# A change to a kernel

A Trainium2 kernel in Tile. Each change is traced through the code before it is run; then its result is given, and at the end why.

## The reference

~~~python
import numpy as np
import jax
import jax.numpy as jnp
def _softmax(x, axis=-1):
    return jax.nn.softmax(x, axis=axis)
def _gelu(x):
    return jax.nn.gelu(x, approximate=True)
def _silu(x):
    return jax.nn.silu(x)
def _sigmoid(x):
    return jax.nn.sigmoid(x)
def _layernorm(x, axis=-1, eps=1e-5):
    m = jnp.mean(x, axis=axis, keepdims=True)
    v = jnp.var(x, axis=axis, keepdims=True)
    return (x - m) / jnp.sqrt(v + eps)
def _scatter_add(tgt, idx, src, axis=0):
    return tgt.at[idx].add(src)
def _segment_sum(src, seg, n):
    return jax.ops.segment_sum(src, seg, n)
kernel_name = 'mk_adj_preln_d1_adj_1024_bb4573'
def setup_inputs(seed: int = 0):
    np.random.seed(seed)
    _w = jnp.asarray
    def _rec_inputs():
        import jax
        import jax.numpy as jnp
        _gk = jax.random.key(seed)
        x = -0.0002928 + 1 * jax.random.normal(jax.random.fold_in(_gk, 1), (2708, 1024), jnp.float32)
        _a = jax.random.bernoulli(jax.random.fold_in(_gk, 2), 0.0014771, (2708, 2708))
        _af = _a.astype(jnp.float32)
        adj = _af
        return x, adj
    x, adj = _rec_inputs()
    def _L0_gnn_setup():
        import jax, jax.numpy as jnp
        import numpy as np
        import math
        SENT_DIM = 1024
        N_SENT = 4096
        key = jax.random.key(seed)
        ks = jax.random.split(key, 8)
        D = SENT_DIM
        s = 1.0 / math.sqrt(D)
        return {'sent_embed': jax.random.normal(ks[0], (N_SENT, D), dtype=jnp.float32), 'adj_tensor': jax.random.randint(ks[1], (N_SENT, N_SENT), 0, 2).astype(jnp.float32), 'W_q': jax.random.uniform(ks[2], (D, D), jnp.float32, -s, s), 'b_q': jax.random.uniform(ks[3], (D,), jnp.float32, -s, s), 'W_k': jax.random.uniform(ks[4], (D, D), jnp.float32, -s, s), 'b_k': jax.random.uniform(ks[5], (D,), jnp.float32, -s, s), 'W_v': jax.random.uniform(ks[6], (D, D), jnp.float32, -s, s), 'b_v': jax.random.uniform(ks[7], (D,), jnp.float32, -s, s)}
    _L0_gnn_all = _L0_gnn_setup()
    _L0_gnn_in = {k: v for k, v in _L0_gnn_all.items() if k in ('W_q', 'b_q', 'W_k', 'b_k', 'W_v', 'b_v', )}
    del _L0_gnn_all
    return {
        "x": x,
        "adj": adj,
        "L0_gnn_W_q": _L0_gnn_in["W_q"],
        "L0_gnn_b_q": _L0_gnn_in["b_q"],
        "L0_gnn_W_k": _L0_gnn_in["W_k"],
        "L0_gnn_b_k": _L0_gnn_in["b_k"],
        "L0_gnn_W_v": _L0_gnn_in["W_v"],
        "L0_gnn_b_v": _L0_gnn_in["b_v"],
    }
def reference(x, adj, L0_gnn_W_q, L0_gnn_b_q, L0_gnn_W_k, L0_gnn_b_k, L0_gnn_W_v, L0_gnn_b_v):
    import jax
    import jax.numpy as jnp
    def _L0_gnn_ref(sent_embed, adj_tensor, W_q, b_q, W_k, b_k, W_v, b_v):
        import jax, jax.numpy as jnp
        import numpy as np
        import math
        SENT_DIM = 1024
        N_SENT = 4096
        q = sent_embed @ W_q.T + b_q
        k = sent_embed @ W_k.T + b_k
        v = sent_embed @ W_v.T + b_v
        scale = 1.0 / math.sqrt(sent_embed.shape[-1])
        z = scale * (q @ k.T)
        spare_z = z * adj_tensor
        spare_z = jnp.where(spare_z == 0.0, jnp.asarray(-10000.0, spare_z.dtype), spare_z)
        attn = jax.nn.softmax(spare_z, axis=1)
        out = attn @ v
        return jax.nn.relu(out)
    h = jnp.maximum(_layernorm(x, axis=-1), 0.0)
    x = x + _L0_gnn_ref(h, adj, L0_gnn_W_q, L0_gnn_b_q, L0_gnn_W_k, L0_gnn_b_k, L0_gnn_W_v, L0_gnn_b_v)
    return x
~~~

## The kernel

This version passes the check below. Parts that the changes do not touch are left out, as marked.

~~~python
import math
from contextlib import ExitStack, nullcontext
import concourse.bass as bass
import concourse.tile as tile
from concourse import mybir
from concourse.masks import make_identity
from concourse._compat import with_exitstack
from concourse.expressions import smin
FT = mybir.dt.float32
U32 = mybir.dt.uint32
I32 = mybir.dt.int32
U16 = mybir.dt.uint16
AF = mybir.ActivationFunctionType
ALU = mybir.AluOpType
AX = mybir.AxisListType
P = 128
NB = 512
WQ = 1
EPS = 1e-5
MASKED = -10000.0
SLOTS = 16
PARTS = 4
RATE = 0.0014771
TW = 18
ROWS = 7
HIGH = 11
EMPTY = (8, 20)
EARLY = 9
SINGLE = 7
NONE = 1e-30
FAR = 20.0
WIDE = 8
def slot_counts(n, count):
    nodes = 2708
    pmf = [math.comb(nodes, k) * RATE**k * (1 - RATE) ** (nodes - k) for k in range(SLOTS + 1)]
    counts = []
    for t in range(count):
        k = 1
        while k < SLOTS:
            above = max(0.0, 1.0 - sum(pmf[: k + 1]))
            if n * above < 0.01 if t == 0 else n * above + 4 * math.sqrt(n * above * (1 - above)) <= t * P:
# ... lines 42 to 58 left out
):
    nc = tc.nc
    N, D = x.shape
    DC = D // P
    NH = D // NB
    scale = 1.0 / math.sqrt(D)
    tiles = [(t, min(P, N - t)) for t in range(0, N, P)]
    NT = len(tiles)
    FULL = N // P
    REST = N - FULL * P
    assert REST
    K = slot_counts(EARLY * P, EARLY) + slot_counts(N - EARLY * P, FULL - EARLY) + [0]
    PW = N // PARTS
# ... lines 72 to 74 left out
    const = ctx.enter_context(tc.tile_pool(name="const", bufs=1, side="left"))
    dram = ctx.enter_context(tc.tile_pool(name="dram", bufs=1, space=bass.MemoryType.DRAM))
    psum = ctx.enter_context(tc.tile_pool(name="psum", bufs=4, space=bass.MemoryType.PSUM))
    h_dram = dram.tile([N, D], FT, name="h_dram")
    q_dram = dram.tile([EARLY * P, D], FT, name="q_dram")
    q_late = dram.tile([(FULL - EARLY) * P, D], FT, name="q_late")
    u_dram = dram.tile([FULL * P, D], FT, name="u_dram")
    m_dram = dram.tile([2, 2, P, 4, NB], FT, name="m_dram")
    tv_dram = dram.tile([4, P, 4, NB], FT, name="tv_dram")
    c_dram = dram.tile([1, D], FT, name="c_dram")
    bp_dram = dram.tile([1, D], FT, name="bp_dram")
    parts = [(0, EARLY), (EARLY, NT)]
    tab_dram = dram.tile([N, TW], FT, name="tab_dram")
    tail_dram = dram.tile([1, D], FT, name="tail_dram")
    ident = const.tile([P, P], FT, name="ident")
    make_identity(nc, ident)
    eps = const.tile([P, 1], FT, name="eps")
    nc.gpsimd.memset(eps, EPS)
    ones = const.tile([P, P], FT, name="ones")
    nc.gpsimd.memset(ones, 1.0)
    before = const.tile([P, P], FT, name="before")
    nc.gpsimd.affine_select(before, ones, pattern=[[1, P]], compare_op=ALU.is_ge, fill=0.0,
                            base=-1, channel_multiplier=-1)
    bq_sb = const.tile([P, DC], FT, name="bq_sb")
    bk_sb = const.tile([P, DC], FT, name="bk_sb")
    bp_sb = const.tile([P, D], FT, name="bp_sb")
    bb_sb = const.tile([P, 1], FT, name="bb_sb")
    hsum = const.tile([P, D], FT, name="hsum")
    nc.gpsimd.memset(hsum, 0.0)
    keys = const.tile([P, NT, SLOTS], FT, name="keys")
    valid = keys
    nc.vector.memset(keys, 0.0)
    total = const.tile([P, NT], FT, name="total")
    nc.vector.memset(total, 0.0)
    tab = const.tile([P, NT, TW], FT, name="tab")
    ptab = tab
    deg = const.tile([P, NT], FT, name="deg")
    bad = const.tile([P, NT], FT, name="bad")
    cap = const.tile([P, NT], FT, name="cap")
    past = const.tile([P, NT], FT, name="past")
    zall = const.tile([P, NT, SLOTS], FT, name="zall")
    nc.vector.memset(zall, 1.0)
    some_edge = const.tile([P, NT], FT, name="some_edge")
# ... lines 118 to 120 left out
    large = const.tile([P, 2], FT, name="large")
    pos_i = const.tile([P, NT], U32, name="pos_i")
    rows_i = const.tile([P, NT], I32, name="rows_i")
# ... lines 124 to 128 left out
    ND = SLOTS + 2
    down_i = const.tile([P, ND], I32, name="down_i")
    nc.gpsimd.iota(down_i, pattern=[[-1, ND]], base=SLOTS, channel_multiplier=0)
    down = const.tile([P, ND], FT, name="down")
# ... lines 133 to 142 left out
    many = const.tile([P, 1], FT, name="many")
    flag = const.tile([P, 1], I32, name="flag")
    first_i = const.tile([P, PARTS, 8], I32, name="first_i")
    nc.gpsimd.iota(first_i, pattern=[[-PW, PARTS], [0, 8]], base=N, channel_multiplier=0)
    first = const.tile([P, PARTS, 8], FT, name="first")
    nc.vector.tensor_copy(first, first_i)
    ph = ExitStack()
    core = ph.enter_context(tc.tile_pool(name="core", bufs=1, side="right"))
    M = core.tile([P, 2, 2, 4, NB], FT, name="M")
    work = ph.enter_context(tc.tile_pool(name="work", bufs=3, side="right"))
    stat = ph.enter_context(tc.tile_pool(name="stat", bufs=4, side="right"))
    search = ExitStack()
    edge = search.enter_context(tc.tile_pool(name="edge", bufs=1, side="right"))
    adj_sb = []
    for i in range(3):
        adj_sb.append(edge.tile([P, PARTS, PW + 8], FT, name=f"adj{i}"))
        nc.vector.memset(adj_sb[i][:, :, PW:], 1.0)
    def row_tile(name):
        return work.tile([P, D], FT, tag="row", name=name, bufs=ROWS)
    def stats(group):
        G = len(group)
        mv = stat.tile([P, 4, 2], FT, tag="mv", name="mv")
        if tiles[group[-1]][1] < P:
            nc.vector.memset(mv, 1.0)
        xs = []
        for i, t in enumerate(group):
            t0, n = tiles[t]
            xt = row_tile(f"x_{t}")
            nc.sync.dma_start(xt[:n], x[t0:t0 + n, :])
            st = stat.tile([P, NH, 6], FT, tag="st", name="st")
            for s in range(NH):
                nc.vector.bn_stats(st[:n, s, :], xt[:n, s * NB:(s + 1) * NB])
            nc.vector.bn_aggr(mv[:n, i, :], st[:n].rearrange("p s k -> p (s k)"))
            xs.append(xt)
        normed.append((group, xs, mv))
    def root():
        group, xs, mv = normed.pop()
        G = len(group)
        mean, var = mv[:, :G, 0], mv[:, :G, 1]
        r = stat.tile([P, 5, 4], FT, tag="r", name="r")
# ... lines 183 to 188 left out
        nc.vector.scalar_tensor_tensor(r[:, 4, :G], mean, -1.0, r[:, 3, :G], op0=ALU.mult, op1=ALU.mult)
        normed.append((group, xs, r))
    def apply():
        group, xs, r = normed.pop(0)
        for i, t in enumerate(group):
            t0, n = tiles[t]
            xt = xs[i]
            nc.scalar.activation(xt[:n], xt[:n], AF.Relu, bias=r[:n, 4, i:i + 1], scale=r[:n, 3, i:i + 1])
            nc.gpsimd.dma_start(h_dram[t0:t0 + n, :], xt[:n])
            nc.vector.tensor_add(hsum[:n], hsum[:n], xt[:n])
    normed, adj_loads = [], []
    def follow(steps):
        for step in steps.split():
            if step == "a":
                apply()
            elif step == "r":
                root()
            elif step[0] == "s":
                lo, hi = step[1:].split("-")
                stats(range(int(lo), int(hi) + 1))
            else:
                adj_loads.append(edges(int(step[1:])))
    def edges(t):
# ... lines 212 to 214 left out
        sized = edge.tile([P, PARTS, PW], mybir.dt.uint8, tag="sized", name="sized")
        nc.scalar.activation(sized[:n], a[:n, :, :PW], AF.Abs, accum_out=total[:n, t:t + 1])
        at = stat.tile([P, PARTS, 8], U32, tag="at", name="at")
        for g in range(PARTS):
            nc.vector.max_index(at[:n, g, :], ones[:n, 0:8], a[:n, g, :])
        cand = stat.tile([P, PARTS, 8], FT, tag="cand", name="cand")
# ... lines 221 to 227 left out
    def half_turned(xt, s):
        pt = psum.tile([P, 4, P], FT, tag="tp", name="pt")
        for c in range(4):
            k = s * 4 + c
            nc.tensor.transpose(pt[:, c, :], xt[:, k * P:(k + 1) * P], ident)
        return pt
    def turned(xt, name):
        hT = work.tile([P, D], FT, tag="hT", name=f"T_{name}", bufs=2).rearrange("p (c q) -> p c q", q=P)
        for s in range(DC // 4):
            nc.scalar.copy(hT[:, s * 4:(s + 1) * 4, :], half_turned(xt, s))
        return hT
    def seeded(row):
        banks = []
        for h in range(NH):
            banks.append(psum.tile([P, NB], FT, tag="acc", name=f"ps{h}"))
            nc.scalar.copy(banks[h], row[:, h * NB:(h + 1) * NB])
        return banks
    def query(hT, banks, name, first=False, between=(), mid=None):
        q = work.tile([P, D], FT, tag="q", name=f"q_{name}", bufs=4)
        order = [(h, c) for h in range(NH) for c in range(DC)]
        if first:
            order.sort(key=lambda hc: hc[1] >= DC // 2)
        for h, c in order:
            if mid is not None and (h, c) == (1, 3):
                mid(mm)
            mm = nc.tensor.matmul(banks[h], hT[:, c, :], M[:, c // 4, h, c % 4, :], start=False,
                                  stop=(c == DC - 1), skip_group_check=True)
        for h in range(NH):
            if h < len(between):
                follow(between[h])
            nc.scalar.copy(q[:, h * NB:(h + 1) * NB], banks[h])
        return q
    ordered = ExitStack()
    ordered.enter_context(tc.manual_schedule(engines={mybir.EngineType.Activation}))
    with tc.tile_pool(name="w", bufs=1, side="left") as wp:
# ... lines 263 to 265 left out
        for o in range(DC):
            wq_sb.append(wp.tile([P, D], FT, name=f"wq{o}"))
            nc.sync.dma_start(wq_sb[o], wq_rows[o * P:(o + 1) * P, :])
            wk_sb.append(wp.tile([P, D], FT, name=f"wk{o}"))
            for part in (slice(0, NB), slice(NB, D)) if o == 0 else (slice(0, D),):
                nc.scalar.dma_start(wk_sb[o][:, part], wk_rows[o * P:(o + 1) * P, part])
        acc_c = work.tile([P, D], FT, tag="q", name="acc_c", bufs=4)
        acc_b = work.tile([P, D], FT, tag="q", name="acc_b", bufs=4)
# ... lines 274 to 282 left out
        bb = stat.tile([P, DC], FT, tag="bb", name="bb", bufs=1)
        bbs = stat.tile([P, 1], FT, tag="bbs", name="bbs", bufs=1)
# ... lines 285 to 287 left out
        def part_of_m(half, g, tag, between=None, behind=None):
            cols = slice(half * NB, (half + 1) * NB)
            acc = [psum.tile([P, NB], FT, tag=tag, name=f"ps_m{g}{i}") for i in range(4)]
            for o in range(DC):
                for i in range(4):
                    c1 = g * 4 + i
                    lhs = wq_sb[o].rearrange("o (p c) -> o c p", c=DC)[:, c1, :]
                    nc.tensor.matmul(acc[i], lhs, wk_sb[o][:, cols], start=(o == 0), stop=(o == DC - 1))
                if o == DC // 2 and between is not None:
                    between()
            for i in range(4):
                dst = M[:, g, :, i, :].rearrange("q j (c p) -> q j c p", p=P)
                pw = P // NH
                if i == 2 and behind is not None:
                    behind()
                nc.scalar.activation(dst[:, :, :, half * pw:(half + 1) * pw],
                                     acc[i].rearrange("q (p j c) -> q j c p", j=2, c=4), AF.Copy, scale=scale)
        follow("s0-3 e0 r e1 a")
        part_of_m(0, 0, "acc")
        follow("s4-7 e2")
        part_of_m(0, 1, "tp")
        c_sb = row_tile("c_sb")
        for acc_v, dst in ((acc_c, c_sb), (acc_b, bp_sb)):
            for half in range(NH):
                ps = psum.tile([P, NB], FT, tag="acc", name="ps_v")
                nc.tensor.matmul(ps, ones, acc_v[:, half * NB:(half + 1) * NB], start=True, stop=True)
                pw = P // NH
                nc.scalar.copy(dst.rearrange("q (c p) -> q c p", c=DC)[:, :, half * pw:(half + 1) * pw],
                               ps.rearrange("q (p c) -> q c p", c=DC))
        ps = psum.tile([P, NB], FT, tag="tp", name="ps_b")
        nc.tensor.matmul(ps[:, 0:1], ones, bbs, start=True, stop=True)
        nc.scalar.copy(bb_sb, ps[:, 0:1])
        nc.sync.dma_start(c_dram, c_sb[0:1, :])
        nc.sync.dma_start(bp_dram, bp_sb[0:1, :])
        junk = work.tile([P, D], mybir.dt.uint8, tag="junk", name="junk_c", bufs=1)
        nc.vector.scalar_tensor_tensor(junk, c_sb, 1.0, c_sb, op0=ALU.mult, op1=ALU.mult, accum_out=large[:, 0:1])
        nc.vector.tensor_mul(large[:, 1:2], bb_sb, bb_sb)
        nc.vector.tensor_scalar(large[:, 0:1], large[:, 0:1], 250000.0 / D, None, op0=ALU.is_gt)
        nc.vector.tensor_scalar(large[:, 1:2], large[:, 1:2], 10000.0, None, op0=ALU.is_gt)
        follow("r e3 a e4 s8-11 e5 r e6 a s12-13 e7 r e8 a")
        part_of_m(1, 0, "tp")
        h_e = {}
        for t in range(2):
            h_e[t] = row_tile(f"h_e{t}")
            nc.sync.dma_start(h_e[t], h_dram[t * P:(t + 1) * P, :])
        follow("s14-15 e9 r e10 a")
        hT = {}
        def turn_first():
            hT[0] = turned(h_e[0], "e0")
        banks = []
        part_of_m(1, 1, "acc", turn_first, lambda: banks.extend(seeded(bp_sb)))
    low = ExitStack()
    tp = low.enter_context(tc.tile_pool(name="tp", bufs=1, side="left", reuse_waits="tile"))
    T = tp.tile([P, 4, 4, NB], FT, name="T")
    half = low.enter_context(tc.tile_pool(name="half", bufs=1, side="left", reuse_waits="tile"))
    def small(name):
        return half.tile([P, NB], FT, tag="half", name=name, bufs=14)
    def ts_of_m(*which):
        flat = M.rearrange("p i j c w -> p i j (c w)")
        t = T.rearrange("p k c w -> p k (c w)")
        for k in which:
            a, b = ((flat[:, 0, 1], flat[:, 0, 0]), (flat[:, 1, 1], t[:, 0]), (flat[:, 1, 1], flat[:, 0, 1]),
                    (flat[:, 1, 0], t[:, 1]))[k]
            nc.vector.tensor_sub(t[:, k], a, b)
    def gather(dst, src, t, w, n, skip=False):
        off = bass.IndirectOffsetOnAxis(ap=ptab.bitcast(U32)[:n, t, w:w + 1], axis=0)
        if skip:
            return nc.gpsimd.indirect_dma_start(out=dst, out_offset=None, in_=src, in_offset=off,
                                                bounds_check=N - 1, oob_is_err=False)
        return nc.gpsimd.indirect_dma_start(out=dst, out_offset=None, in_=src, in_offset=off)
    q_pairs = [(t, t + 1) for t in range(SINGLE, EARLY, 2)] + [(t, t + 1) for t in range(FULL - 2, EARLY - 1, -2)]
    rows_of = {}
    def first_rows(n):
        rows_of[n + 1] = [row_tile(f"qr_{t}") for t in q_pairs[n + 1]]
        for t, row in zip(q_pairs[n + 1], rows_of[n + 1]):
            last = gather(row, h_dram[:, :], t, SLOTS, P)
        return last
    def tiles_of(lo, hi):
        return list(enumerate(tiles))[lo:hi]
    def put(lo, hi):
        puts = []
        for t, (t0, n) in tiles_of(lo, hi):
            put = nc.gpsimd.indirect_dma_start(
                out=tab_dram[:, :], out_offset=bass.IndirectOffsetOnAxis(ap=pos_i[:n, t:t + 1], axis=0),
                in_=tab[:n, t, :], in_offset=None)
            for other in puts:
                tc.declare_no_dep(put.ins, other.ins, reason="rows of a permutation")
# ... lines 375 to 380 left out
        for load in loads:
            for put in puts:
                tc.add_manual_dep(load.ins, put.ins.name,
# ... lines 384 to 386 left out
    def sort():
        s1 = row_tile("sort")
        s2 = work.tile([P, D], FT, tag="q", name="hot", bufs=4)
        found = s1[:, 0:NT * SLOTS].rearrange("p (t s) -> p t s", s=SLOTS)
        nc.vector.tensor_scalar(found, keys, 0.0, None, op0=ALU.is_gt)
        nc.vector.tensor_reduce(deg, found, AX.X, ALU.add)
        nc.vector.tensor_copy(tab[:, :, SLOTS + 1:SLOTS + 2], deg.unsqueeze(2))
        nc.vector.tensor_tensor(bad, deg, total, op=ALU.not_equal)
        nc.vector.tensor_sub(deg, deg, past)
        nc.vector.tensor_scalar_max(deg, deg, -1.0)
        W = ND * NT
        hot = s2[:, 0:W]
        for lo, hi in parts:
            n = hi - lo
            nc.vector.tensor_tensor(hot[:, ND * lo:ND * hi].rearrange("p (d t) -> p d t", d=ND),
                                    deg[:, lo:hi].unsqueeze(1).to_broadcast([P, ND, n]),
                                    down.unsqueeze(2).to_broadcast([P, ND, n]), op=ALU.is_equal)
        ps_in = psum.tile([P, NB], FT, tag="tp", name="ps_in")
        nc.tensor.matmul(ps_in[:, :W], before, hot, start=True, stop=True)
        ps_all = psum.tile([P, NB], FT, tag="tp", name="ps_all")
        nc.tensor.matmul(ps_all[:, :W], ones, hot, start=True, stop=True)
        nc.vector.tensor_scalar(tab.bitcast(U32)[:, :, 0:SLOTS], keys, -1.0, float(N), op0=ALU.mult, op1=ALU.add)
        cnt = s1[:, 0:W]
        nc.vector.tensor_copy(cnt, ps_all[:, :W])
        run = s1[:, W:2 * W]
        nc.vector.tensor_tensor_scan(run, cnt, cnt, 0.0, op0=ALU.add, op1=ALU.max)
        nc.vector.tensor_sub(run, run, cnt)
        nc.vector.tensor_add(run, run, ps_in[:, :W])
        nc.vector.tensor_mul(run, run, hot)
        for lo, hi in parts:
            nc.vector.tensor_reduce(deg[:, lo:hi], run[:, ND * lo:ND * hi].rearrange("p (d t) -> p t d", d=ND),
                                    AX.X, ALU.add)
        placed = nc.vector.tensor_copy(pos_i, deg)
        put(EARLY, NT)
        with tc.issue_after(first_rows(0).ins):
            loaded = put(0, EARLY)
        with tc.issue_after(loaded.ins):
            first_rows(1)
        return placed
    behind = []
    def blocks(xa, xb):
        ops = {}
        def held(name, bank):
            ops[name] = small(name).rearrange("p (c q) -> p c q", q=P)
            nc.scalar.copy(ops[name], bank)
        def put(name, a, b, op):
            ops[name] = small(name).rearrange("p (c q) -> p c q", q=P)
            behind.append(nc.vector.tensor_tensor(ops[name], a, b, op=op))
        def upper():
            held("a11", half_turned(xa, 0))
            held("a12", half_turned(xa, 1))
        def lower():
            held("a22", half_turned(xb, 1))
            a21 = half_turned(xb, 0)
            put("s1", ops["a22"], a21, ALU.add)
            put("s3", ops["a11"], a21, ALU.subtract)
            put("s2", ops["s1"], ops["a11"], ALU.subtract)
            put("s4", ops["a12"], ops["s2"], ALU.subtract)
        return ops, upper, lower
    work_between = (("e11 s16-17 e12", "r e13 a"), ("e14 s18-19 e15", "r e16 a"), ("e17 s20-21 e18", "r e19 a"),
                    ("e20 e21", ""))
    in_t = T.rearrange("p k (a c) w -> p k a (c w)", a=2)
    rows_h = list(h_e.values()) + [in_t[:, k, a, :] for k in (2, 1, 3) for a in range(2)][:SINGLE - 2]
    placed = []
    def sort_here(mm):
        with tc.issue_after(mm.ins):
            placed.append(sort())
    for t in range(SINGLE):
        if t + 2 < SINGLE:
            nc.sync.dma_start(rows_h[t + 2], h_dram[(t + 2) * P:(t + 3) * P, :])
        if t + 1 < SINGLE:
            hT[t + 1] = turned(rows_h[t + 1], f"e{t + 1}")
        ahead_banks = seeded(bp_sb) if t + 1 < SINGLE else None
        if t == SINGLE - 1:
            ops_of = {0: blocks(*rows_of.pop(0))}
            for part in ops_of[0][1:]:
                part()
        q = query(hT.pop(t), banks, f"e{t}", first=(t == 0), between=work_between[t] if t < 4 else (),
                  mid=sort_here if t == 4 else None)
        nc.scalar.dma_start(q_dram[t * P:(t + 1) * P, :], q)
        banks = ahead_banks
        if t == 3:
            search.close()
            att = ph.enter_context(tc.tile_pool(name="att", bufs=1, side="right", reuse_waits="tile"))
            slots = []
            for i in range(HIGH):
                slots.append(att.tile([P, D], FT, name=f"g{i}"))
            for c in range(4):
                for k, (i, j) in enumerate(((0, 0), (0, 1), (1, 1), (1, 0))):
                    nc.sync.dma_start(slots[2 * c + k // 2][:, k % 2 * NB:(k % 2 + 1) * NB], wv[j][:, i * 4 + c, :])
            for i in range(8, HIGH):
                nc.gpsimd.memset(slots[i], 0.0)
        if t == 5:
            rows_of[0] = [row_tile(f"h_e{k}") for k in range(SINGLE, EARLY)]
            for k, row in enumerate(rows_of[0], SINGLE):
                nc.sync.dma_start(row, h_dram[k * P:(k + 1) * P, :])
            nc.sync.dma_start(m_dram[0, 1], M[:, 0, 1])
    assert len(adj_loads) == NT and not normed
    ordered.close()
    with tc.issue_after(placed[0].ins):
        ts_of_m(0, 2, 1, 3)
        for c in range(4):
            b11, b12 = slots[2 * c][:, :NB], slots[2 * c][:, NB:]
            b22, b21 = slots[2 * c + 1][:, :NB], slots[2 * c + 1][:, NB:]
# ... lines 491 to 493 left out
            nc.vector.tensor_sub(b21, b21, b22)
            for k, r in enumerate((b11, b22, b12, b21)):
                nc.sync.dma_start(tv_dram[k][:, c, :], r)
    nc.vector.tensor_sub(bp_sb[:, NB:], bp_sb[:, NB:], bp_sb[:, :NB])
    free = slots + [M.rearrange("p i j (a c) w -> p i j a (c w)", a=2)[:, 0, 1, a, :] for a in range(2)]
    wanted, g_of, tq = [], {}, {}
    def scatter(y, t, n):
        nc.gpsimd.indirect_dma_start(
            out=out, out_offset=bass.IndirectOffsetOnAxis(ap=ptab.bitcast(U32)[:n, t, SLOTS:SLOTS + 1], axis=0),
            in_=y[:n], in_offset=None)
    def fetch(t):
        assert t in formed
        tq[t] = work.tile([P, D], FT, tag="hT", name=f"pq_{t}", bufs=2)
        if t < EARLY:
            gather(tq[t], q_dram[:, :], t, SLOTS, P)
        else:
            nc.gpsimd.dma_start(tq[t], q_late[(t - EARLY) * P:(t - EARLY + 1) * P, :])
        g_of[t] = []
        wanted.extend((t, s) for s in range(K[t]))
    def fill():
        while wanted and free:
            t, s = wanted.pop(0)
            g = free.pop(0)
            gather(g, h_dram[:, :], t, s, P, skip=True)
            g_of[t].append(g)
    def chained(step):
        with tc.issue_after(chain[-1].ins):
            chain.append(step())
    def scores(t, then):
        k = K[t]
        at[t] = list(range(k))
        for s in range(k):
            fill()
            junk = work.tile([P, D], mybir.dt.uint8, tag="junk", name="junk2", bufs=1)
            chained(lambda: nc.vector.scalar_tensor_tensor(
                junk, g_of[t][s], 1.0, tq[t], op0=ALU.mult, op1=ALU.mult, accum_out=zall[:, t, s:s + 1]))
            if s < k - WIDE:
                free.append(g_of[t][s])
            yield 1.3
        tq.pop(t)
        if k > WIDE:
            g_of[t] = g_of[t][k - WIDE:]
            wanted.extend((t, s) for s in range(k - WIDE))
            at[t] = list(range(k - WIDE, k)) + list(range(k - WIDE))
        if then is not None:
            fetch(then)
        fill()
        w = stat.tile([P, SLOTS + 1], FT, tag="w", name=f"w_{t}")
        if t not in EMPTY:
            nc.scalar.activation(w[:, :k], zall[:, t, 0:k], AF.Exp)
        ws[t] = w
    def weights(t):
        k = K[t]
        z, ok = zall[:, t, 0:k], valid[:, t, 0:k]
        w = ws.pop(t)
        m = stat.tile([P, 4], FT, tag="m", name=f"m_{t}")
        coef = stat.tile([P, SLOTS], FT, tag="coef", name="coef")
        u = row_tile(f"u_{t}")
        if t in EMPTY:
            nc.vector.memset(w[:, 0:1], MASKED)
            nc.vector.tensor_scalar(coef[:, :k], ok, -1.0, -MASKED, op0=ALU.add, op1=ALU.mult)
            nc.vector.tensor_mul(w[:, 1:1 + k], z, ok)
            nc.vector.tensor_add(w[:, 1:1 + k], w[:, 1:1 + k], coef[:, :k])
            nc.vector.tensor_reduce(m[:, 0:1], w[:, 0:1 + k], AX.X, ALU.max, negate=True)
            nc.scalar.activation(w[:, 0:1 + k], w[:, 0:1 + k], AF.Exp, bias=m[:, 0:1], accum_out=m[:, 1:2])
            nc.vector.scalar_tensor_tensor(m[:, 2:3], w[:, 0:1], float(N - 1 - k), m[:, 1:2], op0=ALU.mult, op1=ALU.add)
# ... lines 560 to 571 left out
    def sums(t):
        u, coef = us.pop(t)
        for s in range(0 if t in EMPTY else 1, K[t]):
            fill()
            chained(lambda: nc.vector.scalar_tensor_tensor(
                u, g_of[t][s], coef[:, at[t][s]:at[t][s] + 1], u, op0=ALU.mult, op1=ALU.add))
            free.append(g_of[t][s])
            yield 1.3
        fill()
        g_of.pop(t)
        if near(t):
            held[t] = u
        else:
            nc.gpsimd.dma_start(u_dram[t * P:(t + 1) * P, :], u)
        done.add(t)
    def attention(order):
        fetch(order[0])
        with tc.issue_after(chain[-1].ins):
            for lo, hi in parts:
                nc.vector.tensor_scalar(valid[:, lo:hi], ptab.bitcast(U32)[:, lo:hi, 0:SLOTS], float(N) - 0.5, NONE,
                                        op0=ALU.is_lt, op1=ALU.max)
        after = order[1:] + [None, None]
        yield from scores(order[0], after[0])
        for i, t in enumerate(order):
            nxt = after[i]
            ahead = nxt is not None and K[t] + K[nxt] <= HIGH + 1
            part = scores(nxt, after[i + 1]) if nxt is not None else iter(())
            if ahead:
                for _ in range(2):
                    yield next(part, 0.0)
            weights(t)
            yield 0.6
            if ahead:
                yield from part
            yield from sums(t)
            yield from part
    done, held, at, ws, us = set(), {}, {}, {}, {}
    formed = set()
    order = [7, 6, 5, 4, 20, 19, 8, 18, 17, 3, 16, 15, 2, 14, 13, 12, 11, 0, 9, 1, 10]
    assert sorted(order) == list(range(FULL))
    chain = [behind[-1]]
    stream = attention(order)
    spent, now = [0.0], [0]
    def near(t):
        return any(t in unit[1:] for unit in units[:now[0] + 3] if unit[0] == "o")
    def advance(us):
        spent[0] -= us
        while spent[0] < 0:
            step = next(stream, None)
            if step is None:
                break
            spent[0] += step
    def add_block(bank, a, b, last=True):
        for c in range(4):
            nc.tensor.matmul(bank, a[:, c, :], b[:, c, :], start=False, stop=(c == 3), skip_group_check=True)
    def banks_for(row):
        return_ = []
        for h in range(NH):
            return_.append(psum.tile([P, NB], FT, tag="acc", name=f"ps{h}"))
            nc.scalar.copy(return_[h], row[:, h * NB:(h + 1) * NB])
        return return_
    def multiply(ops, banks, results, after, pause):
        X, Z = banks
        add_block(X, ops["a11"], M[:, 0, 0])
        Y = psum.tile([P, NB], FT, tag="acc", name="psy")
# ... lines 637 to 643 left out
        u2 = small("u2")
# ... lines 645 to 657 left out
        after(6)
    lo, hi = slice(0, NB), slice(NB, D)
    def q_results(ta, tb):
        qa = work.tile([P, D], FT, tag="q", name=f"q_{ta}", bufs=4)
        qb = work.tile([P, D], FT, tag="q", name=f"q_{tb}", bufs=4)
        def store(q, t):
            dst = q_dram[t * P:(t + 1) * P, :] if t < EARLY else q_late[(t - EARLY) * P:(t - EARLY + 1) * P, :]
            nc.sync.dma_start(dst, q)
            formed.add(t)
            if t == EARLY - 1:
                formed.update(range(EARLY))
        def c11(X):
            nc.scalar.copy(qa[:, lo], X)
        def c22(Y, p5):
            nc.vector.tensor_add(qb[:, hi], Y, p5)
        def c12(Z, u2):
            nc.vector.tensor_add(qa[:, hi], Z, u2)
            store(qa, ta)
        def c21(Y):
            nc.scalar.copy(qb[:, lo], Y)
            store(qb, tb)
        return c11, c22, c12, c21
    def add_x(y, t, n=P):
        off = bass.IndirectOffsetOnAxis(ap=ptab.bitcast(U32)[:n, t, SLOTS:SLOTS + 1], axis=0)
        nc.gpsimd.indirect_dma_start(out=y[:n], out_offset=None, in_=x, in_offset=off, compute_op=ALU.add)
    def o_results(ta, tb):
        ya = work.tile([P, D], FT, tag="q", name=f"y_{ta}", bufs=4)
        yb = work.tile([P, D], FT, tag="q", name=f"y_{tb}", bufs=4)
        def c11(X):
            nc.scalar.activation(ya[:, lo], X, AF.Relu)
        def c22(Y, p5):
            nc.vector.tensor_add(p5, Y, p5)
            nc.scalar.activation(yb[:, hi], p5, AF.Relu)
        def c12(Z, u2):
            nc.vector.tensor_add(u2, Z, u2)
            nc.scalar.activation(ya[:, hi], u2, AF.Relu)
            if ta == NT - 2:
                nc.sync.dma_start(tail_dram, ya[P - 1:, :])
            add_x(ya, ta)
            sent.append((ya, ta))
        def c21(Y):
            nc.scalar.activation(yb[:, lo], Y, AF.Relu)
            add_x(yb, tb)
            sent.append((yb, tb))
        return c11, c22, c12, c21
    sent = []
    def send(keep=0):
        while len(sent) > keep:
            y, t = sent.pop(0)
            scatter(y, t, P)
    def tail(t):
        n = tiles[t][1]
        y = work.tile([P, D], FT, tag="q", name=f"y_{t}", bufs=4)
        nc.sync.dma_start(y[:n], tail_dram.to_broadcast([n, D]))
        add_x(y, t, n)
        scatter(y, t, n)
    def of_wv(i, j):
        return wv[j][:, i * 4:(i + 1) * 4, :]
    o_pairs = [(order[i], order[i + 1]) for i in range(0, FULL - 1, 2)]
    alone = order[-1]
    units = [("q",) + p for p in q_pairs] + [("o",) + p for p in o_pairs]
    def load_rows(unit):
        kind, *pair = unit
        rows = []
        for t in pair:
            if t in held:
                rows.append(held.pop(t))
                continue
            rows.append(row_tile(f"{kind}r_{t}"))
            if kind == "q":
                gather(rows[-1], h_dram[:, :], t, SLOTS, P)
            else:
                assert t in done, (t, done)
                nc.sync.dma_start(rows[-1], u_dram[t * P:(t + 1) * P, :])
        return rows
    banks_of = {0: banks_for(bp_sb)}
    for h in range(NH):
        ps_h = psum.tile([P, NB], FT, tag="tp", name="ps_h")
        nc.tensor.matmul(ps_h, ones, hsum[:, h * NB:(h + 1) * NB], start=True, stop=True)
        nc.scalar.copy(hsum[:, h * NB:(h + 1) * NB], ps_h)
    last_q = len(q_pairs) - 1
    for n, unit in enumerate(units):
        kind, ta, tb = unit
        now[0] = n
        if 1 <= n <= 3:
            i, j = ((0, 0), (1, 0), (1, 1))[n - 1]
            nc.sync.dma_start(m_dram[i, j], M[:, i, j])
        share = (17.0 if kind == "q" else 18.0) / 7
        nxt = units[n + 1] if n + 1 < len(units) else None
        results = (q_results if kind == "q" else o_results)(ta, tb)
        def after(i):
            if i in (2, 5):
                send()
            if n:
                advance(share)
            if nxt is not None:
                if i == (0 if n else 4):
                    ops_of[n + 1] = blocks(*rows_of.pop(n + 1))
                    ops_of[n + 1][1]()
                if i == (2 if n else 5):
                    ops_of[n + 1][2]()
                if i == 3:
                    banks_of[n + 1] = banks_for(bp_sb)
                if i == 4 and n and n + 2 < len(units):
                    while units[n + 2][0] == "o" and not done.issuperset(units[n + 2][1:]):
                        advance(1.0)
                    rows_of[n + 2] = load_rows(units[n + 2])
            if n == last_q - 1 and i == 4:
                nc.sync.dma_start(bp_sb, bv.to_broadcast([P, D]))
                nc.vector.tensor_sub(bp_sb[:, NB:], bp_sb[:, NB:], bp_sb[:, :NB])
            for k, at in enumerate(((0, 0), (0, 2), (0, 4), (0, 6), (1, 0), (1, 2), (1, 3))):
                if (n - last_q, i) == at:
                    place, src = ((M[:, 0, 0], of_wv(0, 0)), (T[:, 0], tv_dram[0]), (T[:, 1], tv_dram[1]),
                                  (M[:, 1, 0], of_wv(1, 0)), (T[:, 2], tv_dram[2]), (M[:, 1, 1], of_wv(1, 1)),
                                  (T[:, 3], tv_dram[3]))[k]
                    nc.sync.dma_start(place, src)
# ... lines 774 to 777 left out
    zs = work.tile([P, D], FT, tag="hT", name="zs", bufs=2)
# ... lines 779 to 792 left out
    ps_f = psum.tile([P, NB], FT, tag="tp", name="ps_f")
    nc.tensor.matmul(ps_f[:, 0:1], ones, many, start=True, stop=True)
    nc.vector.tensor_copy(flag, ps_f[:, 0:1])
    y = work.tile([P, D], FT, tag="q", name="y_alone", bufs=4)
# ... lines 797 to 800 left out
    X, Z = banks_for(bp_sb)
# ... lines 802 to 814 left out
    with tc.If(some > 0):
        with tc.tile_pool(name="big", bufs=1, side="right") as big, tc.tile_pool(
            name="gen", bufs=1, side="right"
        ) as gen:
            hT = big.tile([P, DC, N], FT, name="hT_all")
            wv_sb = [big.tile([P, DC, NB], FT, name=f"wv{h}") for h in range(NH)]
            for h in range(NH):
                nc.sync.dma_start(wv_sb[h], wv[h])
            c_sb = big.tile([P, D], FT, name="c_all")
            nc.sync.dma_start(c_sb, c_dram.to_broadcast([P, D]))
            bv_sb = big.tile([P, D], FT, name="bv_all")
            nc.sync.dma_start(bp_sb, bp_dram.to_broadcast([P, D]))
            nc.sync.dma_start(bv_sb, bv.to_broadcast([P, D]))
            for t, (t0, n) in enumerate(tiles):
                ht = gen.tile([P, D], FT, tag="ht", name="g_h")
                nc.sync.dma_start(ht[:n], h_dram[t0:t0 + n, :])
                for s in range(DC // 4):
                    pt = psum.tile([P, 4, P], FT, tag="tp", name="g_pt")
# ... lines 833 to 836 left out
            with tc.For_i(0, NT) as i:
                r0 = nc.snap(smin(i * P, N - P))
                rows = bass.ds(r0, P)
                ht = gen.tile([P, D], FT, tag="ht", name="g_hr")
                nc.sync.dma_start(ht, h_dram[rows, :])
                qT = gen.tile([P, DC, P], FT, tag="qT", name="g_qT")
                for k in range(DC):
                    pt = psum.tile([P, 4, P], FT, tag="tp", name="g_ph")
                    nc.tensor.transpose(pt[:, 0, :], ht[:, k * P:(k + 1) * P], ident)
                    nc.vector.tensor_copy(qT[:, k, :], pt[:, 0, :])
                q = gen.tile([P, D + 1], FT, tag="q", name="g_q")
                junk = gen.tile([P, D], FT, tag="junk", name="g_junk")
# ... lines 849 to 851 left out
                aq = [psum.tile([P, NB], FT, tag="acc", name=f"g_q{h}") for h in range(NH)]
                for c in range(DC):
                    mc = gen.tile([P, D], FT, tag="ht", name="g_m")
# ... lines 855 to 862 left out
                xr = gen.tile([P, D], FT, tag="xr", name="g_x")
                nc.sync.dma_start(xr, x[rows, :])
                s_ = gen.tile([P, N], FT, tag="s", name="g_s")
                nc.sync.dma_start(s_, adj[rows, :])
                m = gen.tile([P, 4], FT, tag="m", name="g_m")
                qT = gen.tile([P, DC, P], FT, tag="qT", name="g_qT")
                for k in range(DC):
                    pt = psum.tile([P, 4, P], FT, tag="tp", name="g_pq")
                    nc.tensor.transpose(pt[:, 0, :], q[:, k * P:(k + 1) * P], ident)
                    nc.vector.tensor_copy(qT[:, k, :], pt[:, 0, :])
                for b0 in range(0, N, NB):
                    w = min(NB, N - b0)
                    ps = psum.tile([P, NB], FT, tag="acc", name="g_ps")
# ... lines 876 to 879 left out
                    pen = gen.tile([P, NB], FT, tag="pen", name="g_pen")
# ... lines 881 to 885 left out
                pT = gen.tile([P, NT, P], FT, tag="pT", name="g_pT")
                for kc, (k0, kn) in enumerate(tiles):
                    pt = psum.tile([P, 4, P], FT, tag="tp", name="g_pp")
                    nc.tensor.transpose(pt[:kn, 0, :], s_[:, k0:k0 + kn], ident)
                    nc.vector.tensor_copy(pT[:kn, kc, :], pt[:kn, 0, :])
                au = [psum.tile([P, NB], FT, tag="acc", name=f"g_u{h}") for h in range(NH)]
                for kc, (k0, kn) in enumerate(tiles):
                    hk = gen.tile([P, D], FT, tag="ht", name="g_hk")
# ... lines 894 to 897 left out
                u = gen.tile([P, D + 1], FT, tag="q", name="g_uu")
                for h in range(NH):
                    nc.vector.tensor_copy(u[:, h * NB:(h + 1) * NB], au[h])
                for k in range(DC):
                    pt = psum.tile([P, 4, P], FT, tag="tp", name="g_pu")
                    nc.tensor.transpose(pt[:, 0, :], u[:, k * P:(k + 1) * P], ident)
                    nc.vector.tensor_copy(qT[:, k, :], pt[:, 0, :])
                y = gen.tile([P, D], FT, tag="junk", name="g_y")
                for h in range(NH):
                    cols = slice(h * NB, (h + 1) * NB)
                    ps = psum.tile([P, NB], FT, tag="acc", name="g_po")
# ... lines 909 to 915 left out
    def weight(w, cols):
        w = np.asarray(w).T
        d, e = w.shape
        return w.reshape(d // P, P, e // cols, cols).transpose(2, 1, 0, 3)
    def column(b):
        return np.asarray(b).reshape(-1, P).T
# ... lines 922 to 932 left out
def kernel(**inputs):
# ... lines 934 to 940 left out
    for name, a in _layouts(inputs).items():
        a = _np.ascontiguousarray(a)
        arrays[f"in_{name}_dram"] = a
        args.append(nc.dram_tensor(f"in_{name}_dram", a.shape, _mybir.dt.from_np(a.dtype), kind="ExternalInput").ap())
    out = nc.dram_tensor("out_0_dram", inputs["x"].shape, FT, kind="ExternalOutput").ap()
# ... lines 946 to 950 left out
~~~

## The check

Each version is built for the chip and then run in the instruction-level simulator with its race detector on. The run must end, and the outputs must be finite and agree with the reference within bounds. A version can fail by a data race, a semaphore race, a deadlock, NaN or inf, wrong values, a read of memory that it has not written, or a refusal by the build. The simulator fills memory that was never written with NaN and refuses most reads of bytes that still belong to an earlier tile. Tile gives a tile its slot at its first write; tiles of one tag take their slots in the order in which the code first writes them, while other ready work may be reordered; a deadlock over slots is found when the kernel is built.

## Change 1, to the kernel above

~~~diff
--- before.py
+++ after.py
@@ -24,9 +24,8 @@
 TW = 18
 ROWS = 7
 HIGH = 11
-EMPTY = (8, 20)
-EARLY = 9
-SINGLE = 7
+EMPTY = (6, 20)
+EARLY = 7
 NONE = 1e-30
 FAR = 20.0
 WIDE = 8
@@ -195,7 +194,8 @@
             xt = xs[i]
             nc.scalar.activation(xt[:n], xt[:n], AF.Relu, bias=r[:n, 4, i:i + 1], scale=r[:n, 3, i:i + 1])
             nc.gpsimd.dma_start(h_dram[t0:t0 + n, :], xt[:n])
-            nc.vector.tensor_add(hsum[:n], hsum[:n], xt[:n])
+            if t < EARLY:
+                nc.vector.tensor_add(hsum[:n], hsum[:n], xt[:n])
     normed, adj_loads = [], []
     def follow(steps):
         for step in steps.split():
@@ -247,15 +247,18 @@
         order = [(h, c) for h in range(NH) for c in range(DC)]
         if first:
             order.sort(key=lambda hc: hc[1] >= DC // 2)
+        def evict(h):
+            if h < len(between):
+                follow(between[h])
+            nc.scalar.copy(q[:, h * NB:(h + 1) * NB], banks[h])
         for h, c in order:
             if mid is not None and (h, c) == (1, 3):
+                evict(0)
                 mid(mm)
             mm = nc.tensor.matmul(banks[h], hT[:, c, :], M[:, c // 4, h, c % 4, :], start=False,
                                   stop=(c == DC - 1), skip_group_check=True)
-        for h in range(NH):
-            if h < len(between):
-                follow(between[h])
-            nc.scalar.copy(q[:, h * NB:(h + 1) * NB], banks[h])
+        for h in range(NH) if mid is None else (1,):
+            evict(h)
         return q
     ordered = ExitStack()
     ordered.enter_context(tc.manual_schedule(engines={mybir.EngineType.Activation}))
@@ -355,12 +358,11 @@
             return nc.gpsimd.indirect_dma_start(out=dst, out_offset=None, in_=src, in_offset=off,
                                                 bounds_check=N - 1, oob_is_err=False)
         return nc.gpsimd.indirect_dma_start(out=dst, out_offset=None, in_=src, in_offset=off)
-    q_pairs = [(t, t + 1) for t in range(SINGLE, EARLY, 2)] + [(t, t + 1) for t in range(FULL - 2, EARLY - 1, -2)]
     rows_of = {}
     def first_rows(n):
-        rows_of[n + 1] = [row_tile(f"qr_{t}") for t in q_pairs[n + 1]]
-        for t, row in zip(q_pairs[n + 1], rows_of[n + 1]):
-            last = gather(row, h_dram[:, :], t, SLOTS, P)
+        rows_of[n] = [row_tile(f"qr_{t}") for t in (EARLY + 2 * n, EARLY + 2 * n + 1)]
+        for k, row in enumerate(rows_of[n]):
+            last = gather(row, h_dram[:, :], EARLY + 2 * n + k, SLOTS, P)
         return last
     def tiles_of(lo, hi):
         return list(enumerate(tiles))[lo:hi]
@@ -446,23 +448,19 @@
     work_between = (("e11 s16-17 e12", "r e13 a"), ("e14 s18-19 e15", "r e16 a"), ("e17 s20-21 e18", "r e19 a"),
                     ("e20 e21", ""))
     in_t = T.rearrange("p k (a c) w -> p k a (c w)", a=2)
-    rows_h = list(h_e.values()) + [in_t[:, k, a, :] for k in (2, 1, 3) for a in range(2)][:SINGLE - 2]
+    rows_h = list(h_e.values()) + [in_t[:, k, a, :] for k in (2, 1, 3) for a in range(2)][:EARLY - 2]
     placed = []
     def sort_here(mm):
         with tc.issue_after(mm.ins):
             placed.append(sort())
-    for t in range(SINGLE):
-        if t + 2 < SINGLE:
+    for t in range(EARLY):
+        if t + 2 < EARLY:
             nc.sync.dma_start(rows_h[t + 2], h_dram[(t + 2) * P:(t + 3) * P, :])
-        if t + 1 < SINGLE:
+        if t + 1 < EARLY:
             hT[t + 1] = turned(rows_h[t + 1], f"e{t + 1}")
-        ahead_banks = seeded(bp_sb) if t + 1 < SINGLE else None
-        if t == SINGLE - 1:
-            ops_of = {0: blocks(*rows_of.pop(0))}
-            for part in ops_of[0][1:]:
-                part()
+        ahead_banks = seeded(bp_sb) if t + 1 < EARLY else None
         q = query(hT.pop(t), banks, f"e{t}", first=(t == 0), between=work_between[t] if t < 4 else (),
-                  mid=sort_here if t == 4 else None)
+                  mid=sort_here if t == 3 else None)
         nc.scalar.dma_start(q_dram[t * P:(t + 1) * P, :], q)
         banks = ahead_banks
         if t == 3:
@@ -477,14 +475,11 @@
             for i in range(8, HIGH):
                 nc.gpsimd.memset(slots[i], 0.0)
         if t == 5:
-            rows_of[0] = [row_tile(f"h_e{k}") for k in range(SINGLE, EARLY)]
-            for k, row in enumerate(rows_of[0], SINGLE):
-                nc.sync.dma_start(row, h_dram[k * P:(k + 1) * P, :])
             nc.sync.dma_start(m_dram[0, 1], M[:, 0, 1])
     assert len(adj_loads) == NT and not normed
     ordered.close()
     with tc.issue_after(placed[0].ins):
-        ts_of_m(0, 2, 1, 3)
+        ts_of_m(0, 2, 1)
         for c in range(4):
             b11, b12 = slots[2 * c][:, :NB], slots[2 * c][:, NB:]
             b22, b21 = slots[2 * c + 1][:, :NB], slots[2 * c + 1][:, NB:]
@@ -494,6 +489,7 @@
             nc.vector.tensor_sub(b21, b21, b22)
             for k, r in enumerate((b11, b22, b12, b21)):
                 nc.sync.dma_start(tv_dram[k][:, c, :], r)
+        ts_of_m(3)
     nc.vector.tensor_sub(bp_sb[:, NB:], bp_sb[:, NB:], bp_sb[:, :NB])
     free = slots + [M.rearrange("p i j (a c) w -> p i j a (c w)", a=2)[:, 0, 1, a, :] for a in range(2)]
     wanted, g_of, tq = [], {}, {}
@@ -550,6 +546,7 @@
         coef = stat.tile([P, SLOTS], FT, tag="coef", name="coef")
         u = row_tile(f"u_{t}")
         if t in EMPTY:
+            assert summed
             nc.vector.memset(w[:, 0:1], MASKED)
             nc.vector.tensor_scalar(coef[:, :k], ok, -1.0, -MASKED, op0=ALU.add, op1=ALU.mult)
             nc.vector.tensor_mul(w[:, 1:1 + k], z, ok)
@@ -606,10 +603,10 @@
             yield from sums(t)
             yield from part
     done, held, at, ws, us = set(), {}, {}, {}, {}
-    formed = set()
-    order = [7, 6, 5, 4, 20, 19, 8, 18, 17, 3, 16, 15, 2, 14, 13, 12, 11, 0, 9, 1, 10]
+    formed = set(range(EARLY))
+    order = [5, 4, 3, 0, 2, 1, 7, 8, 9, 10, 11, 12, 13, 14, 15, 6, 16, 17, 18, 20, 19]
     assert sorted(order) == list(range(FULL))
-    chain = [behind[-1]]
+    chain = [placed[0]]
     stream = attention(order)
     spent, now = [0.0], [0]
     def near(t):
@@ -661,11 +658,8 @@
         qa = work.tile([P, D], FT, tag="q", name=f"q_{ta}", bufs=4)
         qb = work.tile([P, D], FT, tag="q", name=f"q_{tb}", bufs=4)
         def store(q, t):
-            dst = q_dram[t * P:(t + 1) * P, :] if t < EARLY else q_late[(t - EARLY) * P:(t - EARLY + 1) * P, :]
-            nc.sync.dma_start(dst, q)
+            nc.sync.dma_start(q_late[(t - EARLY) * P:(t - EARLY + 1) * P, :], q)
             formed.add(t)
-            if t == EARLY - 1:
-                formed.update(range(EARLY))
         def c11(X):
             nc.scalar.copy(qa[:, lo], X)
         def c22(Y, p5):
@@ -713,6 +707,7 @@
         scatter(y, t, n)
     def of_wv(i, j):
         return wv[j][:, i * 4:(i + 1) * 4, :]
+    q_pairs = [(t, t + 1) for t in range(EARLY, FULL, 2)]
     o_pairs = [(order[i], order[i + 1]) for i in range(0, FULL - 1, 2)]
     alone = order[-1]
     units = [("q",) + p for p in q_pairs] + [("o",) + p for p in o_pairs]
@@ -731,34 +726,53 @@
                 nc.sync.dma_start(rows[-1], u_dram[t * P:(t + 1) * P, :])
         return rows
     banks_of = {0: banks_for(bp_sb)}
-    for h in range(NH):
-        ps_h = psum.tile([P, NB], FT, tag="tp", name="ps_h")
-        nc.tensor.matmul(ps_h, ones, hsum[:, h * NB:(h + 1) * NB], start=True, stop=True)
-        nc.scalar.copy(hsum[:, h * NB:(h + 1) * NB], ps_h)
     last_q = len(q_pairs) - 1
+    summed = []
+    def sum_rows(rows, n=P):
+        for row in rows:
+            nc.vector.tensor_add(hsum[:n], hsum[:n], row[:n])
+    def all_rows():
+        for h in range(NH):
+            ps_h = psum.tile([P, NB], FT, tag="tp", name="ps_h")
+            nc.tensor.matmul(ps_h, ones, hsum[:, h * NB:(h + 1) * NB], start=True, stop=True)
+            nc.scalar.copy(hsum[:, h * NB:(h + 1) * NB], ps_h)
+        summed.append(True)
+    ops_of = {0: blocks(*rows_of[0])}
+    for part in ops_of[0][1:]:
+        part()
+    sum_rows(rows_of.pop(0))
     for n, unit in enumerate(units):
         kind, ta, tb = unit
         now[0] = n
         if 1 <= n <= 3:
             i, j = ((0, 0), (1, 0), (1, 1))[n - 1]
             nc.sync.dma_start(m_dram[i, j], M[:, i, j])
-        share = (17.0 if kind == "q" else 18.0) / 7
+        share = (18.0 if kind == "q" else 17.0) / 7
         nxt = units[n + 1] if n + 1 < len(units) else None
         results = (q_results if kind == "q" else o_results)(ta, tb)
         def after(i):
             if i in (2, 5):
                 send()
-            if n:
+            if n or i > 2:
                 advance(share)
             if nxt is not None:
-                if i == (0 if n else 4):
-                    ops_of[n + 1] = blocks(*rows_of.pop(n + 1))
+                if i == 0:
+                    ops_of[n + 1] = blocks(*rows_of[n + 1])
                     ops_of[n + 1][1]()
-                if i == (2 if n else 5):
+                if i == 2:
                     ops_of[n + 1][2]()
+                    rows = rows_of.pop(n + 1)
+                    if nxt[0] == "q":
+                        sum_rows(rows)
+                    if n == last_q - 1:
+                        all_rows()
                 if i == 3:
                     banks_of[n + 1] = banks_for(bp_sb)
-                if i == 4 and n and n + 2 < len(units):
+                if i == 4 and n == 1:
+                    rest = row_tile("h_rest")
+                    gather(rest[:REST], h_dram[:, :], FULL, SLOTS, REST)
+                    sum_rows([rest], REST)
+                if i == 4 and n + 2 < len(units):
                     while units[n + 2][0] == "o" and not done.issuperset(units[n + 2][1:]):
                         advance(1.0)
                     rows_of[n + 2] = load_rows(units[n + 2])
~~~

### Trace

1. The diff, hunk by hunk.
   - Constants: `EMPTY = (6, 20)`, `EARLY = 7`, `SINGLE` removed.
   - `apply`: adds to `hsum` only for `t < EARLY`.
   - `query`: new `evict(h)`, and `evict(0)` runs before `mid`.
   - `first_rows`: gathers sorted tiles `EARLY + 2n` and the next into `rows_of[n]` (tag "row").
   - Early loop: runs over `EARLY`, sort moves from t == 4 to t == 3, and the blocks and `h_e` loads go.
   - `ts_of_m(3)` moves behind the `tv_dram` loop.
   - `weights`: `assert summed`.
   - `formed`, `order` and `chain` change.
   - `store`: always writes `q_late`.
   - `q_pairs`: ascending from 7.
   - Unit loop: `sum_rows`, `all_rows`, `h_rest`; unit 0 now behaves like the others.

2. Sizes. N = 2708, so FULL = 21, REST = 20, NT = 22. `q_dram` has 7*128 = 896 rows and `q_late` has 14*128 = 1792. `parts` is (0,7),(7,22), and W = 18*22 = 396 fits 512 columns. `K` has 7 + 14 + 1 = 22 entries. `store` for t = 20 writes q_late rows 1664 to 1791, inside the tile. The two `EMPTY` tiles are the last full tile of each part.

3. Is `hsum` still the sum of all h rows? `apply` adds nodes 0 to 895. The sort permutes within each part, so sorted tiles 7 to 20 plus the 20 rows of tile 21 are exactly nodes 896 to 2707. `sum_rows(rows_of.pop(0))` takes 7 and 8. `after(2)` at n = 0 takes 9 and 10, and at n = 5 takes 19 and 20. `h_rest` at n == 1 takes tile 21 through `rest[:REST]`, and only rows that the gather wrote are read. `all_rows` runs at n = last_q - 1 = 5, after the last pair is added. Every node is counted once.

4. Sort at t = 3. Are all keys found by then? `evict(0)` runs `follow("e20 e21")` before `mid(mm)`, so `edges(20)` and `edges(21)` are written before `keys` is read. At (1, 3) all eight h = 0 matmuls into banks[0] have been traced, so the copy reads a finished sum. Afterwards only `evict(1)` runs, with `follow("")`. Both halves of q are written once, before `nc.scalar.dma_start(q_dram...)`. The "q" slots are first written in the order q_e3, then `hot`; older q tiles leave with their stores. Nothing circular shows.

5. `rows_h` and T. With EARLY = 7 the list holds 2 + 5 rows, and the last is `in_t[:, 3, 0]`. `ts_of_m(0, 2, 1)` then `(3)` keeps the old order of k, and k = 3 reads `t[:, 1]`, which k = 1 wrote. T[:, 3] is overwritten only after the traced read of row 6; Tile tracks that as write after read. `M[:, 0, 1]` reaches `m_dram[0, 1]` at t == 5, before gathers reuse it.

6. Row slots, seven of them. After sort, "sort" and qr_7 to qr_10 are taken. At n = 0, i = 4, tiles 11 and 12 are loaded, by which time qr_7 and qr_8 have no later readers. The stream holds one `u` at a time, because `sums(t)` ends before the next `weights`. In the o phase there are at most two rows of unit n+1, two held for unit n+2, and one in progress: five. `h_rest` is read once and released. The count stays under seven.

7. Does `fetch` meet its assert? `formed` begins as 0 to 6, all stored in the early loop. Tile 7 is fetched at the end of `scores(1)`, after six tiles of scores and five of sums, several units later at about 18 µs a unit; unit 0 forms 7 and 8. Later tiles follow units in ascending order. For `assert summed`, tile 6 stands at index 15 of `order` and tile 20 at index 19, both far behind n = 5. `slot_counts` is partly left out, so exact K values are not fixed, but the margin is wide.

8. `chain = [placed[0]]` names a VectorE copy. The chained operations are VectorE operations, so the edge has the right engine. `gather` from `q_dram` uses indices below 896 for t < 7, and `q_late` is read by sorted position, matching how the q pairs are now gathered. Indexing agrees.

9. The new `order` also forms `o_pairs`. What depends on a tile's place in its pair? `o_pairs = [(order[i], order[i + 1]) for i in range(0, FULL - 1, 2)]` gives (5,4), (3,0), (2,1), (7,8), (9,10), (11,12), (13,14), (15,6), (16,17), (18,20), and `alone` is 19. In `o_results`, `c12` has `if ta == NT - 2:` followed by `nc.sync.dma_start(tail_dram, ya[P - 1:, :])`. NT - 2 is 20. In the old order the third pair was (20, 19), so ta was 20 there. In the new order 20 is `tb` of (18, 20). No pair has ta == 20, and `c21`, which handles tb, holds no such store.

10. Who else writes `tail_dram`? It is a fresh DRAM tile of [1, D], and the printed code has only that one write. `tail(t)` reads it: `nc.sync.dma_start(y[:n], tail_dram.to_broadcast([n, D]))`, then adds x and scatters to the 20 output rows of tile 21. The call to `tail` lies in left-out lines, but tile 21 is in no pair and is not `alone`, and `tail` is the only printed path for its output rows. The read therefore meets 4096 bytes that nothing wrote. This happens on every schedule.

11. Remaining places. `all_rows` takes two "tp" banks at n = 5 after `lower`, each drained by a ScalarE copy; Tile orders accesses to a bank. Blocks for unit 0 now come after `banks_of[0]`; the 14 "half" slots cover two sets of seven, and n = 0 now follows the pattern of later units. `multiply` is partly left out.

12. Weighing. The sums, the sort move, slot use and fetch order all close. The certain fault is the reordering that places tile 20 second in its pair, so `tail_dram` is never written while `tail` reads it. The forecast is a failure by a read of memory never written; if that read were let through, NaN would reach the last 20 sorted rows.

Verdict before the run: it reads memory that it has not written, or goes out of bounds (chance of passing: 6 in 100).

### Result

The version produced NaN or inf.

~~~text
NonfiniteError: tail_dram_72 has 20480 nan elements, 100%
~~~

## Trying a fix

Steps 9 and 10 found this. The 20480 NaN elements are the 20 by 1024 broadcast read of `tail_dram`, 100% unwritten. The repair must store the last row of tile 20 when it is `tb` too; `c21` does that and keeps the new order.

~~~diff
--- before.py
+++ after.py
@@ -692,4 +692,6 @@
         def c21(Y):
             nc.scalar.activation(yb[:, lo], Y, AF.Relu)
+            if tb == NT - 2:
+                nc.sync.dma_start(tail_dram, yb[P - 1:, :])
             add_x(yb, tb)
             sent.append((yb, tb))
~~~

In `c21` both halves of `yb` should be complete, since `add_x(yb, tb)` uses the whole tile there, and the store precedes that addition of x. Pair (18, 20) is the last pair, so the main risk is a call of `tail` in left-out lines that comes before it; a call after the unit loop is likely. A fault that the NaN hid, in slots or values, is the other risk. A pass is more likely than not. Chance of passing: 77 in 100.

The patched version passed the check.

The run confirms that the store in `c21` reaches `tail_dram` before `tail` loads it, and that values and slots pass; the patched version was not run on a chip. The patch cures the fault and gives up no part of the change. That the call of `tail` follows the unit loop was a guess at left-out lines. A tile 20 left as `alone` would still miss both printed stores; this order does not.

## Why change 1 failed

The rule comes from the code, which stores the tail row for one place in a pair only, together with the checker's NaN fill of unwritten memory. The earlier passing kernel was protected by its pair (20, 19).

By the code a chip is harmed too: the last 20 sorted rows would be built from whatever that DRAM held (not run).

The trace in hindsight. The forecast was right in its cause: steps 9 and 10 decided it. The checker reported the unwritten bytes as NaN, the case step 12 kept second to a refused read.

Step 7's "five of sums" holds only if tiles 2 and 1 miss `K[t] + K[nxt] <= HIGH + 1`; otherwise four sums precede the fetch of tile 7. K rests on left-out lines. Step 11's "two sets of seven" fills all 14 half slots and leaves out `u2 = small("u2")`; `multiply` is partly left out. Step 1's "unit 0 now behaves like the others" is too wide: `if n or i > 2:` still skips `advance(share)` in unit 0 for i = 0 to 2. None of these has a part in the fault.

The pass of the patched version shows that the checked values agree and that no second fault stood behind the NaN in this check.

To carry over. When a change reorders a list that is later cut into pairs, check every test on one member of a pair, such as `ta == NT - 2`. Confirm that the special element still lands in that place, or that the other place has the same side store, so that the store still runs before the read.
